# A change to a kernel

A Trainium2 kernel in Tile for eight cores. Each change is traced through the code before it is run; then its result is given, and at the end why.

## The inputs

From the reference program:

~~~python
kernel_name = 'mk_prb_d1_jaxref_r8_0d6f52'
_drawn_inputs = setup_float32
def setup_float32(seed: int=0):
    np.random.seed(seed)
    _w = jnp.asarray
    def _L0_attn_setup():
        import jax, jax.numpy as jnp
        import numpy as np
        DIM_IN, DIM_K, DIM_V, N_QUERY = (128, 128, 128, 8)
        def _kaiming_uniform(key, shape):
            fan_in = shape[-2] if len(shape) > 1 else shape[-1]
            gain = 1.0 / np.sqrt(3.0)
            bound = gain * np.sqrt(3.0 / fan_in)
            return jax.random.uniform(key, shape, jnp.float32, -bound, bound)
        key = jax.random.key(0)
        kx, kq, kk, kv, ko = jax.random.split(key, 5)
        x = jax.random.normal(kx, (4, 256, DIM_IN), dtype=jnp.float32)
        proj_q = _kaiming_uniform(kq, (N_QUERY, DIM_IN, DIM_K))
        proj_k = _kaiming_uniform(kk, (DIM_IN, DIM_K))
        proj_v = _kaiming_uniform(kv, (DIM_IN, DIM_V))
        proj_o = _kaiming_uniform(ko, (N_QUERY, DIM_IN, DIM_V))
        return {'x': x, 'proj_q': proj_q, 'proj_k': proj_k, 'proj_v': proj_v, 'proj_o': proj_o}
    _L0_attn_in = _L0_attn_setup()
    def _L0_ffn_setup():
        import jax, jax.numpy as jnp
        import numpy as np
        A, M, H = (4, 128, 128)
        E, N = (8, 512)
        key = jax.random.key(0)
        kx, k1, k2 = jax.random.split(key, 3)
        x = jax.random.normal(kx, (A, M, H), dtype=jnp.float32)
        w1 = jax.random.normal(k1, (E, H, N), dtype=jnp.float32) * 0.02
        w2 = jax.random.normal(k2, (E, N, H), dtype=jnp.float32) * 0.02
        return {'x': x, 'w1': w1, 'w2': w2}
    _L0_ffn_in = _L0_ffn_setup()
    _d = {'L0_attn_x': _L0_attn_in['x'], 'L0_attn_proj_q': _L0_attn_in['proj_q'], 'L0_attn_proj_k': _L0_attn_in['proj_k'], 'L0_attn_proj_v': _L0_attn_in['proj_v'], 'L0_attn_proj_o': _L0_attn_in['proj_o'], 'L0_ffn_w1': _L0_ffn_in['w1'], 'L0_ffn_w2': _L0_ffn_in['w2']}
    _x0 = _d['L0_attn_x']
    _d['L0_attn_x'] = jax.random.normal(jax.random.fold_in(jax.random.key(0), 1), (8, 1024, 128), dtype=_x0.dtype)
    del _x0
    return _d
def setup_float32(seed=0):
    import zlib
    import numpy as np
    out = dict(_drawn_inputs(seed))
    spreads = {}
    factors = {}
    for name, (base, spread) in spreads.items():
        noise = np.random.default_rng([zlib.crc32(name.encode()), seed]).standard_normal(out[name].shape)
        drawn = base * np.exp(spread * noise) if base else spread * noise
        out[name] = jnp.asarray(drawn.astype(out[name].dtype))
    for name, factor in factors.items():
        out[name] = (out[name] * factor).astype(out[name].dtype)
    return out
def setup_inputs():
    return {k: jnp.asarray(v).astype(jnp.bfloat16) for k, v in setup_float32(0).items()}
~~~

## The kernel

This version passes the check below.

~~~python
from contextlib import ExitStack
import concourse.bass as bass
from concourse import mybir
from concourse.libnrt import PhysicalAddress, get_dma_mask_from_physical, logical_to_physical_core_id
from concourse.masks import make_identity
BF = mybir.dt.bfloat16
F32 = mybir.dt.float32
ACT = mybir.ActivationFunctionType
ALU = mybir.AluOpType
ET = mybir.EngineType
CORES = ("core_a", "core_b", "hbm")
NH = 8
NB = 8
CB = 2
NC = 5
CQ = CB * 128
SHIFT = 65.0
LIMIT = 1.0
AX = mybir.AxisListType.X
GROUP = [list(range(8))]
def input_shard_spec():
    return {
        "L0_attn_x": (CORES, None, None),
        "L0_ffn_w1": (CORES, None, None),
        "L0_ffn_w2": (CORES, None, None),
    }
def kernel(tc, ins, outs):
    nc = tc.nc
    x = ins["L0_attn_x"][0].rearrange("(p j) d -> p j d", j=NB)
    wq, wk = ins["L0_attn_proj_q"], ins["L0_attn_proj_k"]
    wv, wo = ins["L0_attn_proj_v"], ins["L0_attn_proj_o"]
    w1, w2 = ins["L0_ffn_w1"][0], ins["L0_ffn_w2"][0]
    out = outs[0][:, :, :].rearrange("r (p j) d -> p r (j d)", j=NB)
    x_last = ins["L0_attn_x"][0].rearrange("(h i j) d -> i h j d", h=2, j=NB)
    out_last = outs[0][:, :, :].rearrange("r (h i j) d -> i r h (j d)", h=2, j=NB)
    with ExitStack() as ctx:
        const = ctx.enter_context(tc.sbuf_pool(name="const", bufs=1))
        ptp = ctx.enter_context(tc.sbuf_pool(name="ptp", bufs=5))
        small = ctx.enter_context(tc.sbuf_pool(name="small", bufs=4))
        ring = ctx.enter_context(tc.psum_pool(name="ring", bufs=1))
        def ctile(shape, dt, name):
            return const.tile(shape, dt, name=name)
        xt = ctile([128, NB, 128], BF, "xt")
        xr = ctile([128, 2, 128], BF, "xr")
        xl = ctile([128, 2, 128], BF, "xl")
        wk_t = ctile([128, 128], BF, "wk_t")
        wv_t = ctile([128, 128], BF, "wv_t")
        wo_t = ctile([128, 4, 2, 128], BF, "wo_t")
        wq_t = ctile([128, NH, 128], BF, "wq_t")
        w1_t = ctile([128, 512], BF, "w1_t")
        w2_t = ctile([128, 4, 128], BF, "w2_t")
        wor = wo[:, :, :].rearrange("(a two) d v -> a (two d) v", two=2).rearrange("a (p e) v -> p a e v", e=2)
        wqr = wq[:, :, :].rearrange("h d k -> d h k")
        nc.sync.dma_start(out=xt[:, 0:4], in_=x[:, 0:4])
        nc.scalar.dma_start(out=wv_t[:], in_=wv[:, :])
        nc.sync.dma_start(out=wo_t[:], in_=wor)
        nc.scalar.dma_start(out=xt[:, 4:8], in_=x[:, 4:8])
        nc.scalar.preload_act_table_set("natural_log_exp_and_others")
        nc.sync.dma_start(out=wk_t[:], in_=wk[:, :])
        nc.sync.dma_start(out=wq_t[:, 0:4], in_=wqr[:, 0:4])
        nc.sync.dma_start(out=wq_t[:, 4:8], in_=wqr[:, 4:8])
        for e in range(2):
            nc.gpsimd.dma_start(out=xr[64 * e:64 * e + 64], in_=x_last[:, :, 6 + e])
        nc.sync.dma_start(out=w1_t[:], in_=w1[:, :])
        nc.sync.dma_start(out=w2_t[:], in_=w2[:, :].rearrange("(c n) h -> n c h", n=128))
        warm = ctile([128, 512], BF, "warm")
        nc.vector.memset(warm[:], 0.0)
        eps_t = ctile([128, 1], F32, "eps_t")
        nc.vector.memset(eps_t[:], 1e-5)
        ident = ctile([128, 128], BF, "ident")
        make_identity(nc, ident[:])
        va = ctile([128, NB, NH, 130], BF, "va")
        nc.gpsimd.memset(va[:, :, :, 128:129], 1.0)
        ones = ctile([128, 1], BF, "ones")
        nc.vector.memset(ones[:], 1.0)
        mean_w = ctile([128, 1], BF, "mean_w")
        nc.vector.memset(mean_w[:], 1.0 / 128)
        xn = ctile([128, NB, 128], BF, "xn")
        xnT = ctile([128, NB, 128], BF, "xnT")
        xnTf = xnT[:].rearrange("p j t -> p (j t)")
        kT = ctile([128, NB, 128], BF, "kT")
        qT = ctile([128, NH, 1024], BF, "qT")
        sq = ctile([128, NH, 1024], BF, "sq")
        sqk = ctile([128, 1024], BF, "sqk")
        safe = ctile([128, 5], F32, "safe")
        good = ctile([128, 1], mybir.dt.int32, "good")
        xbar = ctile([128, 1], BF, "xbar")
        nkbar = ctile([128, 1], F32, "nkbar")
        yacc = ctile([128, NB, 128], F32, "yacc")
        yout = ctile([128, NB, 128], BF, "yout")
        every = ctile([128, 3, 8, CQ], BF, "every")
        every_last = ctile([64, 2, 8, CQ], BF, "every_last")
        woT = ctile([128, 1152], BF, "woT")
        bw = ctile([128, NH, 128], BF, "bw")
        ge = ctile([128, 128], BF, "ge")
        gall = ctile([128, 8, 128], BF, "gall")
        g_t = ctile([128, 128], BF, "g_t")
        def slot(dt=F32):
            turn[0] += 1
            tag = f"slot{turn[0] % 3}"
            return ring.tile([128, 1024], dt, name=tag, tag=tag)
        def acc_slot(dt=F32):
            turn[1] += 1
            tag = f"acc{turn[1] % 2}"
            return ring.tile([128, 512 if dt == F32 else 1024], dt, name=tag, tag=tag)
        turn = [0, 0]
        def flat(ap):
            return ap.rearrange("p a b -> p (a b)")
        cc = ctx.enter_context(tc.collective(replica_groups=GROUP, shared_outs=[gall[:], every[:], every_last[:]], sems=1 + NC))
        ctx.enter_context(tc.manual_schedule(engines={ET.PE, ET.Activation, ET.DVE, ET.SP, ET.Pool}))
        st = ctile([128, NB, 6], F32, "st")
        mv = ctile([128, NB, 2], F32, "mv")
        lnv = ctile([128, NB], F32, "lnv")
        rstd = ctile([128, NB], F32, "rstd")
        def stats(js):
            for j in js:
                nc.vector.bn_stats(st[:, j], xt[:, j])
        def aggr(js):
            for j in js:
                nc.vector.bn_aggr(mv[:, j], st[:, j])
        def deviation(js):
            sl = slice(js[0], js[-1] + 1)
            nc.scalar.activation(lnv[:, sl], mv[:, sl, 1], ACT.Ln, bias=eps_t[:])
            nc.scalar.activation(rstd[:, sl], lnv[:, sl], ACT.Exp, scale=-0.5)
        def apply(js, eng=None):
            for j in js:
                (eng or nc.vector).tensor_scalar(xn[:, j], xt[:, j], mv[:, j, 0:1], rstd[:, j:j + 1],
                                                 ALU.subtract, ALU.mult)
        def transposes(u, js, first=False):
            if first:
                xps[u] = acc_slot(BF)
            for j in js:
                i = j - 4 * u
                nc.tensor.transpose(xps[u][:, i * 128:(i + 1) * 128], xn[:, j], ident[:])
        def evac_transposes(u):
            nc.vector.tensor_copy(xnTf[:, u * 512:(u + 1) * 512], xps[u][:, 0:512])
        xps = {}
        def evac_to(eng, dst, src):
            if eng == "a":
                nc.scalar.copy(dst, src)
            else:
                nc.vector.tensor_copy(dst, src)
        def wo_transposes(u):
            ps = acc_slot(BF)
            if u == 0:
                nc.tensor.transpose(ps[:, 0:128], wv_t[:], ident[:])
            for i in range(4):
                nc.tensor.transpose(ps[:, 128 + i * 128:256 + i * 128], wo_t[:, 2 * u + i // 2, i % 2], ident[:])
            if u == 0:
                nc.scalar.copy(woT[:, 0:640], ps[:, 0:640])
            else:
                nc.scalar.copy(woT[:, 640:1152], ps[:, 128:640])
        def bw_half(u, ps):
            rhs = woT[:, 128 + u * 512:640 + u * 512].rearrange("v (a e p) -> v a p e", a=2, e=2)
            nc.tensor.matmul(ps[:, 0:512], woT[:, 0:128], rhs, start=True, stop=True)
            evac_to("v" if u else "a", flat(bw[:, 4 * u:4 * u + 4]), ps[:, 0:512])
        ps = slot()
        for i in range(7):
            nc.tensor.matmul(ps[:, 0:512], warm[:, 0:128], warm[:], start=True, stop=True)
        stats([0, 1])
        aggr([0, 1])
        deviation([0, 1])
        stats([2, 3])
        aggr([2, 3])
        deviation([2, 3])
        wo_transposes(0)
        wo_transposes(1)
        apply([1], nc.gpsimd)
        apply([0])
        kps = slot()
        nc.tensor.matmul(kps[:, 0:1], xn[:, 0], mean_w[:], start=True, stop=True)
        stats([4])
        apply([2, 3])
        nc.vector.tensor_copy(xbar[:], kps[:, 0:1])
        transposes(0, [0, 2, 3, 1], True)
        nc.tensor.matmul(kps[:, 1:2], wk_t[:], xbar[:], start=True, stop=True)
        stats([5, 6, 7])
        evac_transposes(0)
        nc.vector.tensor_scalar(nkbar[:], kps[:, 1:2], -1.0, None, ALU.mult)
        bw_half(0, slot())
        aggr([4, 5, 6, 7])
        deviation([4, 5, 6, 7])
        D = 3
        items = []
        def keys(u, ps, eng):
            nc.tensor.matmul(ps, wk_t[:], xnTf[:, u * 512:(u + 1) * 512], start=True, stop=True)
            if eng == "a":
                nc.scalar.activation(flat(kT[:, 4 * u:4 * u + 4]), ps, ACT.Identity, bias=nkbar[:])
            else:
                nc.vector.tensor_scalar(flat(kT[:, 4 * u:4 * u + 4]), ps, nkbar[:], None, ALU.add)
        def square(eng, dst, src):
            eng.tensor_tensor(dst, src, src, ALU.mult)
        def q_item(c, u, eng, sq_eng=None):
            def fill(ps):
                for i in range(4):
                    nc.tensor.matmul(ps[:, i * CQ:(i + 1) * CQ], wq_t[:, 4 * u + i],
                                     xnTf[:, c * CQ:(c + 1) * CQ] if c < 3 else
                                     flat(xl[:]),
                                     start=True, stop=True)
            def evac(ps):
                q = qT[:, 4 * u:4 * u + 4, c * CQ:(c + 1) * CQ]
                evac_to(eng, q, ps[:].rearrange("p (h q) -> p h q", h=4))
                if sq_eng:
                    square(sq_eng, sq[:, 4 * u:4 * u + 4, c * CQ:(c + 1) * CQ], q)
            items.append((fill, evac, None))
        def v_item(g, t, eng):
            def fill(ps):
                for i in range(4):
                    nc.tensor.matmul(ps[:, i * 256:(i + 1) * 256], xnT[:, 4 * t + i], flat(bw[:, 2 * g:2 * g + 2]),
                                     start=True, stop=True)
            def evac(ps):
                evac_to(eng, va[:, 4 * t:4 * t + 4, 2 * g:2 * g + 2, 0:128],
                        ps[:].rearrange("p (j h d) -> p j h d", j=4, h=2))
            items.append((fill, evac, None))
        def run(item):
            ps = slot()
            item[0](ps)
            item[1](ps)
        nm = ctile([128, 6], BF, "nm")
        nmax = ctile([128, 6], F32, "nmax")
        def norms(ps, col, blocks, at=0, start=True):
            groups = blocks if isinstance(blocks[0], list) else [blocks]
            spans = []
            for g in groups:
                for i, b in enumerate(g):
                    nc.tensor.matmul(ps[:, at + i:at + i + 1], b, ones[:], start=start, stop=True,
                                     skip_group_check=not start)
                spans.append((at, at + len(g)))
                at += len(g)
            for i, (lo, hi) in enumerate(spans):
                nc.vector.reduce_max(nm[:, col + i:col + i + 1], ps[:, lo:hi], axis=AX)
        def decide(ps, cols, at=0, start=True):
            n = len(cols)
            for i, c in enumerate(cols):
                nc.tensor.matmul(ps[:, at + i * 128:at + 128 + i * 128], nm[:, c:c + 1].to_broadcast([128, 128]),
                                 ident[:], start=start, stop=True, skip_group_check=not start)
            nc.vector.reduce_max(nmax[:, cols[0]:cols[-1] + 1],
                                 ps[:, at:at + n * 128].rearrange("p (k t) -> p k t", k=n), axis=AX)
        def verdict(k, q, key):
            nc.vector.tensor_scalar(safe[:, k:k + 1], nmax[:, q:q + 1], nmax[:, key:key + 1], LIMIT, ALU.mult, ALU.is_le)
        def q_squares(h0, h1, c):
            return [sq[:, h, q * 128:(q + 1) * 128] for h in range(h0, h1) for q in range(c * CB, (c + 1) * CB)]
        def larger_squares(c):
            cols = slice(c * CQ, (c + 1) * CQ)
            nc.vector.tensor_tensor(sq[:, 0:4, cols], sq[:, 0:4, cols], sq[:, 4:8, cols], ALU.max)
            nc.vector.tensor_tensor(sq[:, 0:2, cols], sq[:, 0:2, cols], sq[:, 2:4, cols], ALU.max)
        SPARE = CB * 129
        hooks = {}
        def bound_hooks(k, blocks, at, then):
            def last(acc):
                decide(acc, [k + 1], SPARE + 64, False)
                verdict(k, k + 1, 0)
            hooks[at] = lambda acc: norms(acc, k + 1, blocks, SPARE, False)
            hooks[then] = last
        accs = {}
        def blocks_of(c):
            return [2 * c, 2 * c + 1] if c < 3 else [c + 3]
        def s_item(h, c, s, pieces=1):
            state = {}
            blocks = blocks_of(c)
            w = 128 * len(blocks)
            kbs = range(s * 4, s * 4 + 4) if c < 3 else range(NB)
            def fill(ps):
                for i, kb in enumerate(kbs):
                    nc.tensor.matmul(ps[:, i * w:(i + 1) * w], kT[:, kb], qT[:, h, blocks[0] * 128:blocks[0] * 128 + w],
                                     start=True, stop=True)
            def evac(ps):
                state["pt"] = pt = ptp.tile([128, 1024], BF, name="pt", tag="pt")
                k = 4 if c > 1 else 3 if c else 2 if h >= 4 else s
                n = 1024 // pieces
                for i in range(pieces):
                    nc.scalar.activation(pt[:, i * n:(i + 1) * n], ps[:, i * n:(i + 1) * n], ACT.Exp, bias=-SHIFT,
                                         scale=1.0 if c > 2 or (c == 2 and h > D - 2) else safe[:, k:k + 1])
            def post():
                pt = state["pt"]
                if kbs[0] == 0:
                    accs[h, c] = slot() if (h, c) == (NH - 1, NC - 1) else acc_slot()
                acc = accs[h, c]
                for i, kb in enumerate(kbs):
                    for qb in range(len(blocks)):
                        nc.tensor.matmul(acc[:, qb * 129:(qb + 1) * 129], pt[:, i * w + qb * 128:i * w + (qb + 1) * 128],
                                         va[:, kb, h, 0:129], start=(kb == 0 and qb == 0),
                                         stop=(kb == NB - 1 and qb == len(blocks) - 1), skip_group_check=True)
                if (h, c, s) in hooks:
                    hooks[h, c, s](acc)
                if kbs[-1] == NB - 1:
                    finish(h, c)
            items.append((fill, evac, post))
        def ffn_fill(ps):
            for j in range(NB):
                nc.tensor.matmul(ps[:, j * 128:(j + 1) * 128], xnT[:, j] if j < 6 else xl[:, j - 6], g_t[:],
                                 start=True, stop=True)
        def ffn_item():
            def evac(ps):
                nc.vector.tensor_tensor(flat(yacc[:, 0:CB]), ps[:, 0:CQ], flat(yacc[:, 0:CB]), ALU.add)
                nc.vector.tensor_tensor(flat(yacc[:, CB:6]), ps[:, CQ:768], flat(xt[:, CB:6]), ALU.add)
                nc.vector.tensor_tensor(flat(yacc[:, 6:8]), ps[:, 768:1024], flat(xr[:]), ALU.add)
            items.append((ffn_fill, evac, None))
        def slow_path():
            kept = list(turn)
            turn[0] += 1
            turn[1] += 1
            ps = slot()
            ffn_fill(ps)
            nc.vector.tensor_tensor(flat(yacc[:, 0:6]), ps[:, 0:768], flat(xt[:, 0:6]), ALU.add)
            nc.vector.tensor_tensor(flat(yacc[:, 6:8]), ps[:, 768:1024], flat(xr[:]), ALU.add)
            m = ctile([128, 1], F32, "slow_m")
            r = ctile([128, 1], F32, "slow_r")
            pb = ctile([128, NB, 128], BF, "slow_p")
            pT = ctile([128, NB, 128], BF, "slow_pT")
            vh = ctile([128, NB, 130], BF, "slow_v")
            qh = ctile([128, 1024], BF, "slow_q")
            qb = ctile([128, 128], BF, "slow_qb")
            with tc.For_i(0, NH) as h:
                nc.vector.tensor_copy(vh[:, :, 0:129], va[:, :, bass.ds(h, 1), 0:129].rearrange("p k o d -> p k (o d)"))
                nc.vector.tensor_copy(qh[:], qT[:, bass.ds(h, 1), :].rearrange("p o q -> p (o q)"))
                with tc.For_i(0, NB) as b:
                    nc.vector.tensor_copy(qb[:], qh[:, bass.ds(b * 128, 128)])
                    turn[0] = kept[0] + 1
                    ps = slot()
                    for u in range(2):
                        nc.tensor.matmul(ps[:, u * 512:(u + 1) * 512], qb[:], flat(kT[:, 4 * u:4 * u + 4]),
                                         start=True, stop=True)
                    nc.vector.reduce_max(m[:], ps[:], axis=AX, negate=True)
                    nc.scalar.activation(flat(pb[:]), ps[:], ACT.Exp, bias=m[:])
                    pp = slot(BF)
                    for kb in range(NB):
                        nc.tensor.transpose(pp[:, kb * 128:(kb + 1) * 128], pb[:, kb], ident[:])
                    nc.vector.tensor_copy(flat(pT[:]), pp[:])
                    acc = acc_slot()
                    for kb in range(NB):
                        nc.tensor.matmul(acc[:, 0:129], pT[:, kb], vh[:, kb, 0:129],
                                         start=(kb == 0), stop=(kb == NB - 1))
                    nc.vector.reciprocal(r[:], acc[:, 128:129])
                    y = yacc[:, bass.ds(b, 1)].rearrange("p o d -> p (o d)")
                    nc.vector.scalar_tensor_tensor(y, acc[:, 0:128], r[:], y, ALU.mult, ALU.add)
            nc.vector.tensor_copy(yout[:, 0:2 * CB], yacc[:, 0:2 * CB])
            turn[:] = kept
            nc.gpsimd.memset(kT[:], 0.0)
            nc.gpsimd.memset(va[:, :, :, 0:128], 0.0)
        def finish(h, c):
            acc = accs.pop((h, c))
            blocks = blocks_of(c)
            n = len(blocks)
            rl = small.tile([128, CB], F32, name="rl", tag="rl")
            a = acc[:, 0:n * 129].rearrange("p (j d) -> p j d", j=n)
            nc.vector.reciprocal(rl[:, 0:n], a[:, :, 128])
            for i, b in enumerate(blocks):
                prev = xt[:, b] if c == 0 and h == 0 else yacc[:, b]
                nc.vector.scalar_tensor_tensor(yout[:, b] if h == NH - 1 else yacc[:, b],
                                               a[:, i, 0:128], rl[:, i:i + 1], prev, ALU.mult, ALU.add)
            if h == NH - 1 and c > 1:
                gather(c)
        def ffn_weights(ps):
            w1T = ctile([128, 4, 128], BF, "w1T")
            for c in range(4):
                nc.tensor.transpose(ps[:, c * 128:(c + 1) * 128], w1_t[:, c * 128:(c + 1) * 128], ident[:])
            nc.vector.tensor_copy(flat(w1T[:]), ps[:, 0:512])
            def second():
                ps = slot()
                for c in range(4):
                    nc.tensor.matmul(ps[:, 0:128], w1T[:, c], w2_t[:, c], start=(c == 0), stop=(c == 3))
                nc.vector.tensor_copy(ge[:], ps[:, 0:128])
                inc = cc.remote_dma_broadcast_einops(gall[:], ge[:], remote_sem=cc.sems[0], repeat="R p f -> S p R f")
                cc.wait_inc(cc.sems[0], inc, acquire=[gall[:]])
            def third():
                gs = ctile([128, 4, 128], F32, "gs")
                nc.gpsimd.tensor_tensor(gs[:], gall[:, 0:4], gall[:, 4:8], ALU.add)
                nc.gpsimd.tensor_tensor(gs[:, 0:2], gs[:, 0:2], gs[:, 2:4], ALU.add)
                nc.gpsimd.tensor_tensor(g_t[:], gs[:, 0], gs[:, 1], ALU.add)
            second.third = third
            return second
        def gather(c):
            cols = slice(c * CQ, (c + 1) * CQ)
            if c < 3:
                own = [(flat(yout[:, c * CB:(c + 1) * CB]), out[:, 0, cols], lambda r: every[:, c, r])]
                got, rest = every[:, c], out[:, 1:8, cols]
            else:
                last = slice(6 * 128, 8 * 128)
                got, rest = every_last[:, c - 3], out_last[:, 1:8, c - 3, last]
                own = []
                for e in range(2):
                    at = slice((6 + e) * 128, (7 + e) * 128)
                    own.append((yout[64 * e:64 * e + 64, c + 3], out_last[:, 0, c - 3, at],
                                lambda r, e=e: every_last[:, c - 3, r, e * 128:(e + 1) * 128]))
            for mine, place, _ in own:
                nc.sync.dma_start(out=place, in_=mine)
            for arm in tc.SwitchCoreId([ET.Pool, ET.SP], n=256):
                rank = arm.logical % 8
                phys = [logical_to_physical_core_id(arm.logical - rank + r, arm.node_id_4) for r in range(8)]
                root = [p for p in range(128) if physical(p, arm.node_id_4) == arm.logical - rank][0]
                masks = {}
                for r in range(1, 8):
                    p = [p for p in range(128) if physical(p, arm.node_id_4) == arm.logical - rank + r][0]
                    masks[r] = get_dma_mask_from_physical(p, root)
                if rank == 0:
                    total = sum(bin(m).count("1") for m in masks.values()) * len(own)
                    cc.wait_inc(cc.sems[1 + c], total, acquire=[got])
                    nc.sync.dma_start(out=rest, in_=got[:, 1:8])
                else:
                    pa = PhysicalAddress.from_phys(root, node_id=arm.node_id_4)
                    for mine, _, place in own:
                        cc.remote_dma(place(rank), mine, remote_sem=cc.sems[1 + c],
                                      pid=pa.pnc, routing_id=pa.rid, dma_engine_mask=masks[rank])
        def physical(p, node):
            from concourse.libnrt import physical_to_logical_core_id
            return physical_to_logical_core_id(p, node)
        def held(item):
            item()
            fill, evac, post = items.pop()
            ps = slot()
            fill(ps)
            return lambda: evac(ps), post
        keys(0, acc_slot()[:], "v")
        square(nc.gpsimd, sqk[:, 0:512], flat(kT[:, 0:4]))
        first_q, _ = held(lambda: q_item(0, 0, "a"))
        first_q()
        apply([4, 5, 6, 7])
        first_v, _ = held(lambda: v_item(0, 0, "a"))
        second_v, _ = held(lambda: v_item(1, 0, "a"))
        transposes(1, [4, 5, 6, 7], True)
        square(nc.vector, sq[:, 0:4, 0:CQ], qT[:, 0:4, 0:CQ])
        evac_transposes(1)
        first_v()
        second_v()
        s00, p00 = held(lambda: s_item(0, 0, 0))
        bps = acc_slot()
        norms(bps, 1, [[sqk[:, i * 128:(i + 1) * 128] for i in range(4)], q_squares(0, 4, 0)])
        keys(1, acc_slot()[:], "a")
        decide(bps, [1, 2], 128)
        verdict(0, 2, 1)
        third_v, _ = held(lambda: v_item(0, 1, "v"))
        s00()
        square(nc.gpsimd, sqk[:, 512:1024], flat(kT[:, 4:8]))
        s10, p10 = held(lambda: s_item(1, 0, 0))
        third_v()
        turn[1] += 1
        second = ffn_weights(acc_slot(BF))
        s10()
        s20, p20 = held(lambda: s_item(2, 0, 0))
        s20()
        turn[1] += 1
        norms(bps, 0, [sqk[:, 512 + i * 128:640 + i * 128] for i in range(4)], 64)
        p00()
        decide(bps, [0], 384)
        nc.vector.tensor_tensor(nmax[:, 0:1], nmax[:, 0:1], nmax[:, 1:2], ALU.max)
        verdict(1, 2, 0)
        s01, p01 = held(lambda: s_item(0, 0, 1))
        s01()
        p10()
        s11, p11 = held(lambda: s_item(1, 0, 1))
        s11()
        q4, _ = held(lambda: q_item(0, 1, "v", nc.gpsimd))
        q4()
        p01()
        v3, _ = held(lambda: v_item(1, 1, "a"))
        v3()
        p11()
        s21, p21 = held(lambda: s_item(2, 0, 1))
        s21()
        p20()
        items.append((None, None, p21))
        bound_hooks(2, q_squares(4, 8, 0), (2, 0, 1), (3, 0, 0))
        s_item(3, 0, 0)
        v_item(2, 0, "a")
        s_item(3, 0, 1)
        v_item(2, 1, "v")
        s_item(4, 0, 0)
        q_item(1, 0, "v", nc.gpsimd)
        s_item(4, 0, 1)
        q_item(1, 1, "v", nc.gpsimd)
        s_item(5, 0, 0)
        v_item(3, 0, "a")
        s_item(5, 0, 1)
        v_item(3, 1, "v")
        s_item(6, 0, 0)
        s_item(6, 0, 1)
        bound_hooks(3, q_squares(0, 2, 1), (6, 0, 0), (6, 0, 1))
        hooks[5, 0, 1] = lambda acc: larger_squares(1)
        s_item(7, 0, 0)
        ffn_item()
        s_item(7, 0, 1)
        nc.gpsimd.tensor_copy(xl[:].rearrange("p h (e i) -> p h e i", e=2),
                              xnT[:, 6:8].rearrange("p e (h i) -> p h e i", h=2))
        long_from = len(items)
        for h in range(NH):
            s_item(h, 1, 0)
            if h < 4:
                q_item(2 + h // 2, h % 2, "va"[h % 2], nc.gpsimd)
            s_item(h, 1, 1)
        bound_hooks(4, q_squares(0, 2, 2) + q_squares(0, 2, 3), (5, 1, 0), (6, 1, 0))
        hooks[3, 1, 0] = lambda acc: larger_squares(2)
        hooks[4, 1, 0] = lambda acc: larger_squares(3)
        more = hooks[6, 1, 0]
        def last_decision(acc):
            more(acc)
            nc.vector.tensor_reduce(safe[:, 4:5], safe[:], axis=AX, op=ALU.min)
            nc.vector.tensor_copy(good[:], safe[:, 4:5])
        hooks[6, 1, 0] = last_decision
        check_at = len(items) - 1 + D
        for h in range(NH):
            s_item(h, 2, 0)
            s_item(h, 2, 1)
        long_to = len(items)
        for c in (3, 4):
            for h in range(NH):
                s_item(h, c, 0, 2 if c == 4 and h == NH - 1 else 1)
        n = len(items)
        posted = 0
        for i in range(n + 2):
            if i < n and items[i][0]:
                fill, evac, _ = items[i]
                ps = slot()
                fill(ps)
                evac(ps)
            lag = 2 if i < long_from or i >= long_to else D
            while posted <= i - lag:
                if items[posted][2]:
                    items[posted][2]()
                posted += 1
            if i == check_at:
                ok = nc.values_load(good[0:1, 0:1], min_val=0, max_val=1)
                with tc.If(ok == 0, preferred_fallthrough_block=False):
                    slow_path()
                gather(0)
                gather(1)
            if i == 0:
                bw_half(1, slot())
            if i == 1:
                second()
            if i == 5:
                second.third()
~~~

## The check

Each version is built for the chip and then run in the instruction-level simulator with its race detector on. The run must end, and the outputs must be finite and agree with the reference within bounds. A version can fail by a data race, a semaphore race, a deadlock, NaN or inf, wrong values, a read of memory that it has not written, or a refusal by the build. The simulator fills memory that was never written with NaN and refuses most reads of bytes that still belong to an earlier tile. Tile gives a tile its slot at its first write; tiles of one tag take their slots in the order in which the code first writes them, while other ready work may be reordered; a deadlock over slots is found when the kernel is built. The race detector takes semaphore waits and drains, with what follows from them, as order. Queue order serves between TensorE's matmuls and transposes, except in the row-tile case below; on another engine it does not order a compute instruction's write after an earlier compute instruction's read, whatever the distance. It also counts as data races, when nothing orders them, two engines on one PSUM bank and 32-partition quadrant, reads included; two matmuls from different row tiles of one tiling mode into one bank and quadrant; and two Pool instructions in which different Q7 cores both read or both write the same 16 partitions, the cores being counted from each operand's start partition. A wait on an engine's compute instruction covers its earlier compute instructions. Most reads of SBUF or PSUM bytes last written under another tensor's name are refused, padding included.

## Change 1, to the kernel above

~~~diff
--- before.py
+++ after.py
@@ -15,7 +15,7 @@
 NC = 5
 CQ = CB * 128
 SHIFT = 65.0
-LIMIT = 1.0
+LIMIT = 125.0 ** 2
 AX = mybir.AxisListType.X
 GROUP = [list(range(8))]
 def input_shard_spec():
@@ -465,6 +465,7 @@
         v_item(2, 0, "a")
         s_item(3, 0, 1)
         v_item(2, 1, "v")
+        long_from = len(items)
         s_item(4, 0, 0)
         q_item(1, 0, "v", nc.gpsimd)
         s_item(4, 0, 1)
@@ -474,15 +475,14 @@
         s_item(5, 0, 1)
         v_item(3, 1, "v")
         s_item(6, 0, 0)
+        ffn_item()
         s_item(6, 0, 1)
-        bound_hooks(3, q_squares(0, 2, 1), (6, 0, 0), (6, 0, 1))
-        hooks[5, 0, 1] = lambda acc: larger_squares(1)
+        bound_hooks(3, q_squares(0, 2, 1), (5, 0, 1), (6, 0, 0))
+        hooks[5, 0, 0] = lambda acc: larger_squares(1)
         s_item(7, 0, 0)
-        ffn_item()
         s_item(7, 0, 1)
         nc.gpsimd.tensor_copy(xl[:].rearrange("p h (e i) -> p h e i", e=2),
                               xnT[:, 6:8].rearrange("p e (h i) -> p h e i", h=2))
-        long_from = len(items)
         for h in range(NH):
             s_item(h, 1, 0)
             if h < 4:
~~~

### Trace

1. Hunks in order.
   - `LIMIT` goes from 1.0 to 15625. It feeds `verdict`, so `safe`, `good` and the `If`.
   - `long_from` moves before `s_item(4,0,0)`, which changes the lag, the `pt` slots and the post order.
   - `ffn_item()` moves between the two `s_item(6,0,*)`, touching `yacc`, `g_t`, `xl` and a `slot` tag.
   - Bound 3's hooks move to (5,0,0), (5,0,1) and (6,0,0), touching `sq`, `nm[:,4]`, `nmax[:,4]`, `safe[:,3]` and spare `acc` columns.
   - The old `ffn_item` and `long_from` lines go.

2. Item numbers: 0 is `p21`, 1 s300, 2 v, 3 s301, 4 v. `long_from` is 5. Then 5 s400, 6 q(1,0), 7 s401, 8 q(1,1), 9 s500, 10 v, 11 s501, 12 v, 13 s600, 14 ffn, 15 s601, 16 s700, 17 s701, 18 s(0,1,0). The count is unchanged, so `check_at` and the slot rotation at the slow path are too.

3. Which branch does the new limit select? Layer-normed rows have squared norm near 128. The weight bound is 1/sqrt(128), so a q or k element has variance about 1/3 and a squared norm near 42, with extremes perhaps near 80. The elementwise maximum over four heads in `larger_squares` raises the bound to about 140. The largest product is about 140*80 = 11200, under 15625. So `safe` should be 1 and the slow path be skipped; were the product larger, `if ok == 0` would still run the slow path.

4. Is the fast path finite? It computes `exp(s - 65)` with a score deviation near 4. Typical terms lie around e^-50 to e^-80, about 1e-22 to 1e-35, inside the fp32 and bf16 normal range. Overflow would need s above 150, and a permitted s is at most about 125. Each row sum has ordinary positive terms, so `reciprocal` is finite. The shift cancels in `acc * rl`.

5. Does the fast `yacc` sum stay right? `finish(0,0)` writes `yacc[:,0:2]` from `xt` plus head 0, back in `p01`. ffn at i=14 adds to those blocks and writes blocks 2..7 afresh. `finish(7,0)`, which writes `yout`, comes with post 17 at i=20. `finish(0,1)` reads `yacc[:,2:4]` when item 20 or later is posted. All are DVE accesses to a tracked tile, and ffn falls before the first use of each of blocks 2..7.

6. ffn inputs: `g_t` is produced by `third` at i=5. `xl` is written by the `nc.gpsimd.tensor_copy` that runs while the item list is built, before the loop, even though its line follows `ffn_item()`; `ffn_fill` is only called at i=14. Both writers precede the read. The broadcast behind `g_t` is issued at i=1 and does not depend on ffn, so the earlier PE wait forms no cycle.

7. Lag: at i=4 the posts reach item 2; at i=5, lag 3, none are added; at i=6 item 3 goes. In the densest stretch, i=18, `pt` tiles 15, 16, 17 and 18 live together: four of `bufs=5`. A new `pt` therefore never awaits a later post.

8. Does `safe[:,2]` still arrive in time? Its verdict is in post (3,0,0), item 1, at i=3, still lag 2. s400 reads it at i=5. In time.

9. Bound 3: the squares of q(1,0) and q(1,1) are issued at i=6 and i=8. `larger_squares(1)` runs in post 9 at i=12, `norms` in post 11 at i=14, `decide` and `verdict` in post 13 at i=16. The first reader of `safe[:,3]` is s(0,1,0) at i=18. No key of `hooks` collides with bounds 2 or 4.

10. PSUM for the moved hooks: `norms` writes columns 258..261 of head 5's acc, `decide` columns 322..449 of head 6's, both without start. The Trainium skill's PSUM page says a `first_mm` clears the bits of the whole bank on its quadrants, and writes on clear bits overwrite. Each acc began with `start=(kb == 0 and qb == 0)` over 128 partitions in its s=0 post, and the spare columns were untouched since. So both writes overwrite. `nm[:,4]` carries the result from one acc to the other. Head 6's later matmuls go to columns 0..257, not 322..449, and Tile orders them against the DVE read of that bank.

11. Acc tags: head 5 is finished in post 11 after its `norms` hook; head 7 takes that tag in post 16. Head 6 uses the other one. No tile is asked for before its predecessor's last reader is issued.

12. Weighing: nothing found fails. The riskiest access is the earlier read of `xl` and `g_t` in `ffn_fill`, closed by `tensor_copy(xl...)` preceding the loop and by `if i == 5: second.third()`. The newly live fast path is finite by step 4. The forecast is a pass.

Verdict before the run: it passes the check (chance of passing: 93 in 100).

### Result

The version passed the check.

## Why change 1 passed

A near version read memory that it had not written, or went out of bounds:

~~~text
concourse.bass_interp.WorkerFailure: Worker process crashed during simulation: 1 (exit code 1), 2 (exit code 1), 3 (exit code 1), 4 (exit code 1), 5 (exit code 1), 6 (exit code 1), 7 (exit code 1), 8 (exit code 1)
Worker 1 raised RuntimeError: Attempt to read data for sbuf tensor safe_148 (id: 27) accessed memory that's uninitialized
(The other workers' errors are in this exception's `raised`, and on stderr.)
~~~

From that version to this one:

~~~diff
--- before.py
+++ after.py
@@ -478,6 +478,6 @@
         ffn_item()
         s_item(6, 0, 1)
-        bound_hooks(3, q_squares(0, 2, 1), (6, 0, 0), (6, 0, 1))
-        hooks[5, 0, 1] = lambda acc: larger_squares(1)
+        bound_hooks(3, q_squares(0, 2, 1), (5, 0, 1), (6, 0, 0))
+        hooks[5, 0, 0] = lambda acc: larger_squares(1)
         s_item(7, 0, 0)
         s_item(7, 0, 1)
~~~

A place easily broken is `safe[:,3]`. `s_item(0, 1, 0)`, item 18, is its first reader, through `scale=... safe[:, k:k + 1]` with `k` equal to 3.

Moving `long_from` to item 5 gives a lag of `D`, 3, at this point. In the loop, `evac(ps)` precedes the posts of the same trip. The verdict must therefore be in item 14 or earlier, posted by trip 17.

The line `bound_hooks(3, q_squares(0, 2, 1), (5, 0, 1), (6, 0, 0))` puts it in item 13, posted at trip 16. `larger_squares(1)` moves with it to item 9, posted at trip 12, and `norms` runs at trip 14.

The near version kept `(6, 0, 1)`. That is item 15, posted at trip 18, after item 18's `activation` had been issued. Its message, an uninitialized read of `safe_148`, fits that activation; the message names no column, but the two versions differ only in the places of bound 3's hooks, whose verdict writes column 3.

In the kernel before change 1 `(6, 0, 1)` was item 14, with lag 2 below `long_from` equal to 18, so its verdict came at trip 16. The rule, that a read must be issued after its write, comes from the code's order and the message.

On a chip. No chip run of this version is shown, and a pass in the simulator leaves that open.

The trace in hindsight. The forecast was right. Step 9 decided it: the verdict in post 13 at i=16, the reader at i=18, which recounts correctly. Step 12 named the `xl` and `g_t` reads as riskiest; the near run shows that the `safe[:,3]` margin was tighter, one trip to spare.

Steps 3 and 4 rested on estimates of the norms. The pass bears out finite, agreeing values on these inputs, without showing which branch ran. "Each row sum has ordinary positive terms" has a firmer support in the code: `nkbar` subtracts the mean key of block 0, so each query's largest score is at least about 0 and its sum at least about e^-65.

To carry over. When a change lengthens the lag of a software-pipelined loop or moves items in it, recompute the trip at which each deferred hook writes and compare it with the first reader's trip, noting that this loop issues `evac` before the posts of the same trip.
